# A change to a kernel

A Trainium2 kernel in raw Bass. Each change is traced through the code before it is run; then its result is given, and at the end why.

## The inputs

From the reference program:

~~~python
kernel_name = 'mk_flamingo_gated_d4_seqx_r4_a2a067'
~~~

The reference program's inputs, by name, type and shape:

~~~text
x: float32 [16, 128, 256]
ctx_1024: float32 [16, 128, 256]
fside_Bx1xSxS2_0: float32 [16, 1, 128, 128]
mask_BxSxS2_bk0: bool [16, 128, 128]
mask_BxS2_bk0: bool [16, 128]
g_xattn: float32 [4]
g_ffn: float32 [4]
L0_xattn_Wq: float32 [256, 256]
L0_xattn_bq: float32 [256]
L0_xattn_Wk: float32 [256, 256]
L0_xattn_bk: float32 [256]
L0_xattn_Wv: float32 [256, 256]
L0_xattn_bv: float32 [256]
L0_xattn_Wo: float32 [256, 256]
L0_xattn_bo: float32 [256]
L0_ffn_router_w: float32 [8, 256]
L0_ffn_gate_w: float32 [8, 704, 256]
L0_ffn_up_w: float32 [8, 704, 256]
L0_ffn_down_w: float32 [8, 256, 704]
L1_xattn_Wq: float32 [256, 256]
L1_xattn_bq: float32 [256]
L1_xattn_Wk: float32 [256, 256]
L1_xattn_bk: float32 [256]
L1_xattn_Wv: float32 [256, 256]
L1_xattn_bv: float32 [256]
L1_xattn_Wout: float32 [256, 256]
L1_xattn_bout: float32 [256]
L1_ffn_gate_w: float32 [8, 256]
L1_ffn_gate_bias: float32 [8]
L1_ffn_w1: float32 [8, 512, 256]
L1_ffn_w2: float32 [8, 256, 512]
L1_ffn_w3: float32 [8, 512, 256]
L1_ffn_sw1: float32 [512, 256]
L1_ffn_sw2: float32 [256, 512]
L1_ffn_sw3: float32 [512, 256]
L2_xattn_Wq: float32 [256, 256]
L2_xattn_bq: float32 [256]
L2_xattn_Wk: float32 [256, 256]
L2_xattn_bk: float32 [256]
L2_xattn_Wv: float32 [256, 256]
L2_xattn_bv: float32 [256]
L2_xattn_Wo: float32 [256, 256]
L2_xattn_bo: float32 [256]
L2_ffn_phi_w: float32 [2048, 256]
L2_ffn_phi_b: float32 [2048]
L2_ffn_expert_w: float32 [64, 256, 256]
L2_ffn_expert_b: float32 [64, 256]
L3_xattn_W_Q: float32 [256, 1024]
L3_xattn_W_K: float32 [256, 1024]
L3_xattn_W_V: float32 [256, 1024]
L3_xattn_W_O: float32 [1024, 256]
L3_ffn_Wq: float32 [256, 512]
L3_ffn_bq: float32 [512]
L3_ffn_bn_gamma: float32 [64]
L3_ffn_bn_beta: float32 [64]
L3_ffn_sub_key0: float32 [32, 32]
L3_ffn_sub_key1: float32 [32, 32]
L3_ffn_expert_down: float32 [256, 256]
L3_ffn_expert_up: float32 [256, 256]
~~~

## The kernel

This version passes the check below. Parts that the changes do not touch are left out, as marked.

~~~python
import numpy as np
import concourse.bass as bass
from concourse import mybir
F32, BF16, I32, U8 = mybir.dt.float32, mybir.dt.bfloat16, mybir.dt.int32, mybir.dt.uint8
ALU, ACT, AX = mybir.AluOpType, mybir.ActivationFunctionType, mybir.AxisListType
BYTES = {F32: 4, BF16: 2, I32: 4, U8: 1}
P = 128
B, S, D = 16, 128, 256
T = B * S
KD = D // P
HEADS = 16
EPS = 1e-5
SBUF_END = 229344
BIG = 2.0 ** 100
# ... lines 15 to 21 left out
QH, QD, NKEY, TOPK = 8, 64, 32, 4
class Signal:
    def __init__(self, semaphore, unit, start):
        self.semaphore, self.unit, self.start, self.value = semaphore, unit, start, start
    def up(self):
        self.value += self.unit
        return self.semaphore, self.unit
    def at(self, n):
        return self.semaphore, self.start + n * self.unit
    def now(self):
        return self.semaphore, self.value
class Core:
    def __init__(self, nc, d, out):
        self.nc, self.d, self.out = nc, d, out
        self.signals, self.retired, self.names = {}, [], 0
        self.floor, self.limit, self.at = nc.sbuf_base // 32 * 32 + 32, SBUF_END, 0
        self.ahead = {}
        self.banks = [nc.alloc_psum_tensor(f"bank{i}", [P, 512], F32).ap() for i in range(8)]
        self.freed = [None] * 8
        self.turns, self.turn_bank = 0, {}
        self.x = self.sb("x_residual", [P, B, D])
        self.xn = self.sb("x_normed", [P, B, D])
        self.xnT = self.sb("x_normed_T", [P, KD, T])
        self.ctxT = self.sb("context_T", [P, KD, T])
        self.ident = self.sb("identity", [P, P])
        self.ones = self.sb("ones", [P, P])
        self.before = self.sb("strictly_before", [P, P])
        self.neg_ident = self.sb("minus_identity", [P, P], BF16)
# ... lines 50 to 55 stand in the diff
        self.meanvar = self.sb("ln_mean_var", [P, B, 2])
        self.vareps = self.sb("ln_var_eps", [P, B])
        self.rstd = self.sb("ln_rstd", [P, B])
        self.vstep = self.named("vector_step")
        self.astep = self.named("scalar_step")
        self.gstep = self.named("gpsimd_step")
        self.consts = self.named("constants_set")
        self.gates_loaded = self.named("gates_loaded", 16)
        self.gates_set = self.named("gates_set")
        self.x_loaded = [self.named(f"x_loaded{i}", 16) for i in range(8)]
        self.ctx_loaded = [self.named(f"context_loaded{i}", 16) for i in range(4)]
        self.ln_var = self.named("ln_variance")
        self.ln_rstd = self.named("ln_rstd")
        self.xn_ready = self.named("x_normed")
        self.xn_turned = self.named("x_normed_turned")
        self.xnT_ready = self.named("x_normed_T")
        self.x_gated = self.named("x_with_output_bias")
# ... lines 73 to 84 left out
    def sb(self, name, shape, dtype=F32):
        ap, self.floor = self.place(name, shape, dtype, self.floor)
        return ap
# ... lines 88 to 90 left out
    def tmp(self, name, shape, dtype=F32):
        ap, self.at = self.place(name, shape, dtype, self.at)
# ... lines 93 to 95 left out
        return self.nc.dram_tensor(name, shape, dtype, kind="Internal").ap()
    def take(self, *banks):
        for event in {self.freed[i] for i in banks if self.freed[i]}:
            self.nc.tensor.wait_ge(*event)
        for i in banks:
            self.freed[i] = None
    def turn(self, key):
        i = self.turn_bank[key] = 6 + self.turns % 2
        self.turns += 1
        self.take(i)
        return i
    def transpose(self, out, in_):
        return self.nc.tensor.transpose(out, in_, self.ident)
    def ln_stats(self, b):
        v = self.nc.vector
        v.bn_stats(self.stats[:, b, :], self.x[:, b, :]).then_inc(*self.vstep.up())
        v.wait_ge(*self.vstep.now())
        v.bn_aggr(self.meanvar[:, b, :], self.stats[:, b, :]).then_inc(*self.ln_var.up())
    def ln_power(self, s, b):
        g = self.nc.gpsimd
        g.wait_ge(*self.ln_var.at(s * B + b + 1))
        g.tensor_scalar(self.vareps[:, b:b + 1], self.meanvar[:, b, 1:2], EPS, None, ALU.add).then_inc(*self.gstep.up())
        g.wait_ge(*self.gstep.now())
        g.tensor_tensor(self.rstd[:, b:b + 1], self.vareps[:, b:b + 1], self.half_power[:, 0:1],
                        ALU.pow).then_inc(*self.ln_rstd.up())
    def ln_apply(self, s, b):
        v = self.nc.vector
        v.wait_ge(*self.ln_rstd.at(s * B + b + 1))
        v.tensor_scalar(self.xn[:, b, :], self.x[:, b, :], self.meanvar[:, b, 0:1], self.rstd[:, b:b + 1],
                        ALU.subtract, ALU.mult).then_inc(*self.xn_ready.up())
    def ln_turn(self, s, b):
        t = self.nc.tensor
        i = self.turn(("ln", s, b))
        t.wait_ge(*self.xn_ready.at(s * B + b + 1))
        self.transpose(self.banks[i][:, 0:P], self.xn[:, b, 0:P])
        self.transpose(self.banks[i][:, P:2 * P], self.xn[:, b, P:2 * P]).then_inc(*self.xn_turned.up())
        self.freed[i] = self.xnT_ready.at(s * B + b + 1)
    def ln_keep(self, s, b):
        a = self.nc.scalar
        bank = self.banks[self.turn_bank["ln", s, b]]
        a.wait_ge(*self.xn_turned.at(s * B + b + 1))
        a.activation(self.xnT[:, :, b * P:(b + 1) * P], bank[:, 0:KD * P].rearrange("p (k t) -> p k t", k=KD),
                     ACT.Copy).then_inc(*self.xnT_ready.up())
    def update(self, b, y, gate):
        self.nc.vector.scalar_tensor_tensor(
            self.x[:, b, :], y, self.gates[:, gate:gate + 1], self.x[:, b, :], ALU.mult, ALU.add).then_inc(*self.vstep.up())
class Begin:
    s = 0
    def __init__(self, c):
        self.c = c
    def pool(self):
        c, g = self.c, self.c.nc.gpsimd
        for m, value in ((c.ident, 0.0), (c.identb, 0.0), (c.neg_ident, 0.0), (c.ones, 1.0), (c.onesb, 1.0),
                         (c.half_power, -0.5)):
            g.memset(m, value).then_inc(*c.consts.up())
        g.wait_ge(*c.consts.at(6))
        for m, value in ((c.ident, 1.0), (c.identb, 1.0), (c.neg_ident, -1.0)):
            g.affine_select(out=m, in_=m, compare_op=ALU.not_equal, fill=value, base=0,
                            pattern=[[-1, P]], channel_multiplier=1).then_inc(*c.consts.up())
        g.affine_select(out=c.before, in_=c.ones, compare_op=ALU.is_gt, fill=0.0, base=0,
                        pattern=[[1, P]], channel_multiplier=-1).then_inc(*c.consts.up())
    def dve(self):
        c, v = self.c, self.c.nc.vector
        v.wait_ge(*c.consts.at(10))
# ... lines 160 to 165 stand in the diff
    def act(self):
# ... lines 167 to 173 stand in the diff
    def sp(self):
        c, q = self.c, self.c.nc.sync
        q.dma_start(c.gates[:, 0:4], c.d["g_xattn"].to_broadcast([P, 4])).then_inc(*c.gates_loaded.up())
        q.dma_start(c.gates[:, 4:8], c.d["g_ffn"].to_broadcast([P, 4])).then_inc(*c.gates_loaded.up())
        self.load_x(0)
        self.load_x(2)
    def sp_rest(self):
        c, q = self.c, self.c.nc.sync
        for g in range(4):
            cols = slice(g * 4 * P, (g + 1) * 4 * P)
            q.dma_start(c.ctxT[:, :, cols], c.d["ctxT"][:, :, cols]).then_inc(*c.ctx_loaded[g].up())
            if g < 3:
                self.load_x(4 * g + 4)
                self.load_x(4 * g + 6)
    def tail_dve(self, k):
        c = self.c
        if k < B:
            if k % 2 == 0:
                c.nc.vector.wait_ge(*c.x_loaded[k // 2].at(1))
            c.ln_stats(k)
        if 2 <= k < B + 2:
            c.ln_apply(0, k - 2)
    def tail_pool(self, k):
        if k < B:
            self.c.ln_power(0, k)
    def tail_pe(self, k):
        if 2 <= k < B + 2:
            self.c.ln_turn(0, k - 2)
    def tail_act(self, k):
        if 2 <= k < B + 2:
            self.c.ln_keep(0, k - 2)
    def attention_may_begin(self, engine):
        pass
    def all_taken(self, engine):
        pass
class Attention:
    def __init__(self, c, layer, dk, group, scale, mask, tail, ahead):
        self.c, self.layer, self.dk, self.group, self.scale, self.mask = c, layer, dk, group, scale, mask
        self.tail, self.ahead = tail, ahead
        self.s = 2 * layer
        small = self.small = dk == 16
        self.bias = small
# ... lines 216 to 218 left out
        tok = self.tok = group * P
        c.at = c.floor
        t = c.tmp
        self.wq, self.wk, self.wv = t("wq", [P, KD, width]), t("wk", [P, KD, width]), t("wv", [P, KD, width])
        self.wo = t("wo", [P, tiles, D])
# ... lines 224 to 230 left out
            self.kT = [t("kT", [P, tiles, tok]) for _ in range(2)]
# ... lines 232 to 234 left out
        self.probs = [t("probsT", [P, 4, P]) for _ in range(4)]
        self.maxes = [t("row_max", [P, 2, 4], BF16) for _ in range(2)]
        self.recips = [t("recips", [P, HEADS]) for _ in range(2)]
        self.o_row = [t("attn_out", [P, HEADS, dk]) for _ in range(2)]
        self.o_col = [t("attn_outT", [P, tiles, P]) for _ in range(2)]
        if self.bias:
            self.bq, self.bk = t("bq", [P, tiles]), t("bk", [P, tiles])
# ... lines 242 to 254 left out
        sig = c.named
        self.weights_loaded = sig("attention_weights", 16)
        self.projected = sig("projected")
# ... lines 258 to 261 left out
        self.v_kept = sig("values")
        self.ones_set = sig("values_ones")
        self.scored, self.maxed = sig("scores_for_max"), sig("row_maxima")
        self.shifted, self.exped = sig("scores_less_max"), sig("probabilities")
        self.weighed, self.o_kept = sig("values_weighed"), sig("attention_normed")
        self.o_turned, self.o_col_kept = sig("attention_turned"), sig("attention_T")
        self.o_projected = sig("attention_projected")
        self.gbo_set = sig("gated_output_bias")
# ... lines 270 to 276 left out
    def projections(self, g):
        keys, queries = ([(g, kind, m) for m in range(self.tiles)] for kind in "kq")
        values = [(g, "v", (bi, h)) for bi in range(self.group) for h in range((self.width + 511) // 512)]
        if g:
            return keys + queries + values
        return keys + values + queries if self.layer else queries + keys + values
    def order_projections(self):
        groups, units = B // self.group, 2 * B
        self.first = self.projections(0)
        early = [x for x in self.projections(1) if x[1] != "q"] if self.small else []
        self.early = early
        self.behind = {u: [] for u in range(units + 9)}
        todo = []
        for u in range(units):
            b, pair = u // 2, u % 2
            if b % self.group == 0 and pair == 0:
                if b // self.group + 1 < groups:
                    todo = [x for x in self.projections(b // self.group + 1) if x not in early]
# ... lines 295 to 297 left out
        order = self.first + early + [x for u in range(units) for x in self.behind[u]]
        self.place_of = {x: i for i, x in enumerate(order)}
# ... lines 300 to 302 left out
    def operands(self, h, b, exact):
        g, bi = b // self.group, b % self.group
# ... lines 305 to 311 left out
    def pe_project(self, x):
        c, t, (g, kind, m) = self.c, self.c.nc.tensor, x
        tok, i = self.tok, self.c.turn((self.layer, x))
        bank = c.banks[i]
        if kind == "v":
            bi, half = m
            b = g * self.group + bi
            cols = min(self.width, 512)
# ... lines 320 to 327 left out
        src, w = (c.ctxT, self.wk) if kind == "k" else (c.xnT, self.wq)
# ... lines 329 to 340 left out
    def pe_scores_for_max(self, u):
# ... lines 342 to 349 left out
                t.wait_ge(*self.qb_kept.at(max(self.narrow_of[g, x, self.tiles - 1] for x in "qk") + 1))
# ... lines 351 to 367 left out
        c.freed[0] = c.freed[1] = self.maxed.at(u + 1)
    def pe_scores_for_exp(self, u, products):
# ... lines 370 to 389 left out
        c.freed[2] = c.freed[3] = self.exped.at(u + 1)
    def pe_times_v(self, u):
        c, t = self.c, self.c.nc.tensor
        b, pair = u // 2, u % 2
        g, bi = b // self.group, b % self.group
# ... lines 395 to 442 left out
        c.freed[i] = c.ln_var.at((self.s + 1) * B + b + 1)
    def pe(self):
        c, units = self.c, 2 * B
# ... lines 446 to 475 left out
        c, a, (g, kind, m) = self.c, self.c.nc.scalar, x
        bank = c.banks[c.turn_bank[self.layer, x]]
        tok, dst = self.tok, g % 2
# ... lines 479 to 520 left out
    def act_exp(self, u):
        c, a = self.c, self.c.nc.scalar
        a.wait_ge(*self.shifted.at(u + 1))
        if u >= 2:
            a.wait_ge(*self.weighed_at(u - 2))
        for j in range(2):
            a.activation(self.probs[2 * (u % 2) + j].rearrange("p h q -> p (h q)"), c.banks[2 + j],
                         ACT.Exp, scale=self.scale).then_inc(*(self.exped if j else c.astep).up())
    def act(self):
        c, units = self.c, 2 * B
# ... lines 531 to 553 left out
    def dve_project(self, x):
        c, v, (g, kind, m) = self.c, self.c.nc.vector, x
        bank = c.banks[c.turn_bank[self.layer, x]]
        tok, dst = self.tok, g % 2
        if kind == "v":
            if not self.bias:
                return
            bi = m[0]
# ... lines 562 to 572 left out
        y, part = self.raw[n % 2], self.parts[n // 2 % 2]
# ... lines 574 to 581 left out
    def dve_max(self, u):
        c, v = self.c, self.c.nc.vector
        v.wait_ge(*self.scored.at(u + 1))
        if u >= 2:
            v.wait_ge(*self.shifted.at(u - 1))
        for j in range(2):
            v.tensor_reduce(self.maxes[u % 2][:, j, :], c.banks[j].rearrange("p (h k) -> p h k", h=4),
                            AX.X, ALU.max).then_inc(*(self.maxed if j else c.vstep).up())
    def dve_normalize(self, b, r):
# ... lines 591 to 607 left out
    def dve_out(self, b):
        c, v = self.c, self.c.nc.vector
        i = c.turn_bank[self.layer, "out", b]
        v.wait_ge(*self.o_projected.at(b + 1))
        if self.bias:
            v.wait_ge(*c.x_gated.at(self.layer * B + b + 1))
        c.update(b, c.banks[i][:, 0:D], self.layer)
        v.wait_ge(*c.vstep.now())
        c.ln_stats(b)
    def dve(self):
        c, v, units = self.c, self.c.nc.vector, 2 * B
# ... lines 619 to 666 left out
    def pool_pair(self, b):
# ... lines 668 to 671 left out
        for n, dst in enumerate((self.r_q[i], self.r_k[i])):
# ... lines 673 to 680 left out
    def pool(self):
        c, g, units = self.c, self.c.nc.gpsimd, 2 * B
# ... lines 683 to 707 left out
    def sp_pair(self, b):
        c, q, i = self.c, self.c.nc.sync, b % 2
        if b >= 2:
            q.wait_ge(*self.pair_biased.at(b - 1))
            q.wait_ge(*self.any_set.at(b - 1))
        for n, (rel, keep) in enumerate((("rel", "keep"), ("relT", "keepT"))):
            q.dma_start(self.rel[i][n], c.d[rel][b]).then_inc(*self.pair_loaded[i].up())
            q.dma_start(self.keep[i][n], c.d[keep][b]).then_inc(*self.pair_loaded[i].up())
    def sp_store_parts(self, x):
        q, (g, kind, m) = self.c.nc.sync, x
        q.wait_ge(*self.lo_kept.at(self.narrow_of[x] + 1))
        if g >= 2:
            q.wait_ge(*self.stack_loaded[kind][g % 2].at(TERMS * (g // 2)))
        q.dma_start(self.parts_dram[kind][g % 2].rearrange("s (m p) c -> p s m c", p=P),
                    self.parts[self.narrow_of[x] // 2 % 2]).then_inc(*self.parts_stored[kind][g % 2].up())
    def sp_load_stack(self, kind, g):
        q, dk, i = self.c.nc.sync, self.dk, g % 2
        q.wait_ge(*self.parts_stored[kind][i].at(g // 2 + 1))
        if g >= 2:
            q.wait_ge(*self.weighed_at(2 * (g - 1) * self.group - 1))
        for s, which in enumerate(QPARTS if kind == "q" else KPARTS):
            q.dma_start(self.stack[kind][i][s * dk:(s + 1) * dk, :, :],
                        self.parts_dram[kind][i][which].rearrange("(d h) c -> d h c", d=dk)).then_inc(*self.stack_loaded[kind][i].up())
    def sp(self):
        c, q, d, units = self.c, self.c.nc.sync, self.c.d, 2 * B
        pre = f"L{self.layer}_"
# ... lines 734 to 738 left out
        for dst, src in loads:
            q.dma_start(dst, src).then_inc(*self.weights_loaded.up())
# ... lines 741 to 747 left out
        last = self.tiles - 1
# ... lines 749 to 759 left out
            self.sp_load_stack("k", 1)
        for u in range(units):
            if u == self.ahead_unit():
                self.tail.all_taken(q)
                self.ahead.ahead_sp()
            if self.mask == "pairs" and u % 2 == 1 and u // 2 + 3 < B:
                self.sp_pair(u // 2 + 3)
            if self.small:
                for x in self.behind[u - 1] if u else ():
                    if x[1] != "v" and x[2] == last:
                        self.sp_load_stack(x[1], x[0])
# ... lines 771 to 776 stand in the diff
        self.s = 2 * layer + 1
        self.shared = layer == 1
        self.gate = 4 + layer
        self.blocks = T * topk // P + experts - 1
        self.chunks = -(-inter // P)
        self.last_rows = inter - (self.chunks - 1) * P
        self.wide = KD * 2 * inter + self.chunks * D
        self.groups, n = [], 0
        while n < self.chunks:
            k = 2 if n + 2 < self.chunks or (n + 2 == self.chunks and self.last_rows == P) else 1
            self.groups.append(list(range(n, n + k)))
# ... lines 788 to 790 left out
        c.limit = SBUF_END - 512
# ... lines 792 to 796 left out
    def ahead_dve(self):
        if self.layer == 0:
            self.c.bias_parts.dve()
    def ahead_sp(self):
# ... lines 801 to 803 left out
        q.dma_start(self.router, c.d[f"L{self.layer}_router"]).then_inc(*self.router_loaded.up())
        if self.shared:
            q.dma_start(self.bias8, c.d["L1_gate_bias"].to_broadcast([P, 8])).then_inc(*self.router_loaded.up())
            q.dma_start(self.shared_w, c.d["L1_shared"]).then_inc(*self.shared_loaded.up())
    def begin(self, front):
        c, topk, blocks, sig = self.c, self.topk, self.blocks, self.c.named
        self.front = front
        c.at = c.floor
        c.limit = SBUF_END
# ... lines 813 to 815 left out
        self.attention_limit, c.limit = c.limit, min(c.limit, self.ahead_limit)
# ... lines 817 to 819 left out
        self.cols = [t("block_T", [P, KD, P]) for _ in range(2)]
# ... lines 821 to 825 left out
        self.zeros = t("zeros", [P, 2 * D])
# ... lines 827 to 852 left out
        c.limit = self.attention_limit
# ... lines 854 to 860 left out
        c.freed[o] = self.cols_kept.at(i + 1)
    def pe_up(self, s):
        c, t, inter = self.c, self.c.nc.tensor, self.inter
        kind, i = self.steps[s]
# ... lines 865 to 885 left out
    def pe_down(self, s):
        c, t = self.c, self.c.nc.tensor
        kind, i = self.steps[s]
# ... lines 889 to 897 left out
        c.freed[o] = self.y_kept.at(s + 1)
    def pe(self):
# ... lines 900 to 913 left out
        c.freed[0] = c.freed[1] = self.pos_set.at(self.topk)
        for s in range(len(self.steps) + 1):
            if s < len(self.steps):
                kind, i = self.steps[s]
# ... lines 918 to 929 left out
        for s, (kind, i) in enumerate(self.steps):
# ... lines 931 to 1043 left out
        kind, i = self.steps[s]
        bank = c.banks[4 + s % 2][:, 0:D]
# ... lines 1046 to 1139 left out
    def attention_may_begin(self, engine):
        engine.wait_ge(*self.y_kept.at(len(self.steps)))
        for i in range(self.blocks - 3, self.blocks):
            engine.wait_ge(*self.y_stored[i % 3].at(i // 3 + 1))
    def all_taken(self, engine):
        engine.wait_ge(*self.tile_done.at(B * self.topk))
# ... lines 1146 to 1161 left out
    def tail_pool(self, k):
        if k < B:
            for m in range((k + 7) * self.topk, min((k + 8) * self.topk, B * self.topk)):
                self.pool_gather(m)
            self.c.ln_power(self.s + 1, k)
    def tail_pe(self, k):
        if 2 <= k < B + 2:
            self.c.ln_turn(self.s + 1, k - 2)
    def tail_act(self, k):
        if 2 <= k < B + 2:
            self.c.ln_keep(self.s + 1, k - 2)
class BiasParts:
    def __init__(self, c):
        self.c = c
        c.limit = SBUF_END
        self.y, self.part = c.high("slot_bias", [ST, P]), c.high("slot_bias_parts", [ST, 3, P], BF16)
        self.dram = c.dram("phi_b_parts", [3, SLOTS], BF16)
        self.loaded, self.split, self.stored = (c.named("slot_bias_loaded", 16), c.named("slot_bias_split"),
                                                c.named("slot_bias_stored", 16))
# ... lines 1181 to 1189 left out
    def sp(self):
        c, q = self.c, self.c.nc.sync
        q.dma_start(self.y, c.d["phi_b"].rearrange("a (s p) -> (a s) p", p=P)).then_inc(*self.loaded.up())
        q.wait_ge(*self.split.at(1))
        q.dma_start(self.dram.rearrange("n (s p) -> s n p", p=P), self.part).then_inc(*self.stored.up())
        q.wait_ge(*self.stored.at(1))
class Soft:
    s = 5
    def __init__(self, c):
        self.c = c
        c.limit = SBUF_END
        self.phi, self.phi_at = c.high("phiT", [P, KD, SLOTS]), c.limit
        self.phib = c.high("phi_b_parts", [3, SLOTS], BF16)
        self.low = c.limit
        self.phi_loaded = c.named("phi_loaded", 16)
    def ahead_dve(self):
        pass
    def ahead_sp(self):
        q = self.c.nc.sync
        q.dma_start(self.phib, self.c.bias_parts.dram).then_inc(*self.phi_loaded.up())
        q.dma_start(self.phi, self.c.d["phiT"]).then_inc(*self.phi_loaded.up())
    def begin(self, front):
        c, sig, self.front = self.c, self.c.named, front
        self.group, self.nd, self.ne = 4, 6, 3
        c.at, c.limit = c.floor, self.low
# ... lines 1215 to 1229 left out
        c.limit = SBUF_END
        c.at = self.phi_at
        self.xtT = t("slots_normed_T", [P, KD, SLOTS])
        c.at = lg_at
        self.yt = t("slot_outputs", [P, ST, D])
        c.at = comb_at
        self.ew = [t("expert_w", [P, 4, KD, D]) for _ in range(self.ne)]
        c.at = disp_at
# ... lines 1238 to 1286 left out
        c.freed[o] = self.sums_kept.at(n + 1)
# ... lines 1288 to 1294 left out
        c.freed[i] = self.xtT_kept.at(s + 1)
# ... lines 1296 to 1306 left out
        c.freed[o] = self.yt_made.at(s + 1)
# ... lines 1308 to 1383 left out
    def dve_weights(self, b):
# ... lines 1385 to 1388 left out
        L, W = self.lg[b % 2], self.disp[b % self.nd]
# ... lines 1390 to 1418 left out
        target, src = self.acc[:, j:j + 2, :], c.banks[4 + n % 2].rearrange("p (s d) -> p s d", d=D)
# ... lines 1420 to 1523 left out
    def attention_may_begin(self, engine):
        engine.wait_ge(*self.c.xnT_ready.at((self.s + 2) * B))
    def all_taken(self, engine):
        pass
    def tail_pe(self, k):
        pass
    def tail_act(self, k):
        pass
    def tail_dve(self, k):
        pass
    def tail_pool(self, k):
        pass
class Peer:
# ... lines 1537 to 1540 left out
        c.limit, c.at = SBUF_END, c.floor
        t = c.tmp
        self.wq, self.down, self.up = t("wq", [P, KD, QH * QD]), t("downT", [P, KD, D]), t("up", [P, 2, D])
        self.bq, self.gamma, self.beta = t("bq", [P, self.QT]), t("gamma", [P, 1]), t("beta", [P, 1])
        self.keys = t("keys", [P, 32])
# ... lines 1546 to 1548 left out
    def ahead_dve(self):
        pass
# ... lines 1551 to 1564 left out
        c, sig, QT, NG = self.c, self.c.named, self.QT, self.NG
        c.at = self.weights_end
        t = c.tmp
        self.keysq, self.kn = t("keys_sq", [P, 32]), t("key_norm", [P, 1])
        self.kdiag, self.kT = t("keys_diag", [P, P]), t("keys_diag_T", [P, P])
# ... lines 1570 to 1590 left out
        self.q_made, self.q_kept, self.q_stat = sig("peer_queries"), sig("peer_queries_kept"), sig("query_stats")
# ... lines 1592 to 1629 left out
        c.freed[sbank] = self.s_kept.at(b + 1)
# ... lines 1631 to 1635 left out
        c.freed[nbank] = self.n_kept.at(b + 1)
    def pe_experts(self, b):
        t = self.c.nc.tensor
        bank = self.misc(("experts", b))
# ... lines 1640 to 1648 left out
        bank = self.misc(("out", b))
# ... lines 1650 to 1654 left out
    def pe(self):
# ... lines 1656 to 1668 left out
        bank = self.misc("keys")
# ... lines 1670 to 1674 left out
        bank = self.misc("moments")
# ... lines 1676 to 1703 left out
    def act(self):
# ... lines 1705 to 1707 left out
        for g in range(4):
            for m in range(QT):
                n = g * QT + m
                a.wait_ge(*self.q_made.at(n + 1))
                a.activation(self.q[:, m, g * 512:(g + 1) * 512], c.banks[n % 4], ACT.Identity,
                             bias=self.bq[:, m:m + 1]).then_inc(*self.q_kept.up())
# ... lines 1714 to 1820 left out
    def dve_out(self, b):
        c = self.c
        c.nc.vector.wait_ge(*self.out_made.at(b + 1))
        c.nc.vector.scalar_tensor_tensor(c.x[:, b, :], self.misc_bank(("out", b))[:, 0:D], c.gates[:, 7:8], c.x[:, b, :],
                                         ALU.mult, ALU.add).then_inc(*self.x_out.up())
# ... lines 1826 to 1834 left out
    def dve_rest(self, b):
# ... lines 1836 to 1840 left out
        v.tensor_reduce(self.restw[b % 2], halves[:, 0, :, D // NKEY:], AX.XY, ALU.add).then_inc(*self.rest_made.up())
# ... lines 1842 to 1854 left out
    def pool_norms(self, b):
        c, g = self.c, self.c.nc.gpsimd
        g.wait_ge(*self.n_kept.at(b + 1))
        g.tensor_tensor(self.inv[b % 2], self.inv[b % 2], c.half_power[:, 0:1].to_broadcast([P, self.NG]), ALU.pow).then_inc(*self.inv_made.up())
    def pool(self):
        c, g, NG, rows = self.c, self.c.nc.gpsimd, self.NG, D // NKEY
        spread = lambda m: m[:, :, None].to_broadcast([P, NG, NKEY])
        g.wait_ge(*self.front.o_projected.at(B))
# ... lines 1863 to 1871 left out
        for b in range(B):
# ... lines 1873 to 1876 left out
            g.tensor_tensor(self.ex, s, self.v8[:, :, 0:1].to_broadcast([P, NG, NKEY]), ALU.subtract).then_inc(*self.less_made.up())
# ... lines 1878 to 1880 left out
            g.tensor_tensor(s, s, spread(self.zsum), ALU.mult).then_inc(*self.w_made.up())
            halves = s.rearrange("p (h c) k -> p c h k", c=2)
            first = halves[:, 0, :, 0:rows][:, :, :, None].to_broadcast([P, QH, rows, NKEY])
# ... lines 1884 to 1887 left out
            g.tensor_tensor(prod.rearrange("p h (i j) -> p h i j", i=rows), first, second, ALU.mult).then_inc(*self.prod_made.up())
            last = prod[:, 0, D - 1:D]
            g.wait_ge(*self.prod_made.at(b + 1))
            g.wait_ge(*self.rest_made.at(b + 1))
            g.tensor_tensor(last, last, rest, ALU.add).then_inc(*self.prod_done.up())
    def sp(self):
        c, q = self.c, self.c.nc.sync
        for b in range(B):
            q.wait_ge(*self.x_out.at(b + 1))
            q.dma_start(c.out[b], c.x[:, b, :]).then_inc(*self.stored.up())
        q.wait_ge(*self.stored.at(B))
def emit(stage):
    stage.pe()
    stage.act()
    stage.dve()
    stage.pool()
    stage.sp()
def program(nc, d, out):
    c = Core(nc, d, out)
    begin = Begin(c)
# ... lines 1908 to 1926 stand in the diff
                 "sorted_x_zeroed", "block_rows_loaded0", "block_rows_loaded1", "block_rows_loaded2",
                 "block_rows_loaded3", "expert_w_loaded0", "expert_w_loaded1", "expert_w_loaded2", "expert_w_loaded3"]
    soft.begin(front)
    emit(soft)
    peer = Peer(c)
    front = Attention(c, 3, 64, 2, 0.125, "keys", soft, peer)
    peer.front = front
    emit(front)
    peer.begin()
    emit(peer)
def laid_out(x):
# ... lines 1938 to 1941 left out
    d["ctxT"] = rows(np.ascontiguousarray(a["ctx_1024"].reshape(T, D).T))
    d["mask_keys"] = a["mask_BxS2_bk0"].reshape(1, T)
    d["rel"] = a["fside_Bx1xSxS2_0"][:, 0]
    d["relT"] = np.ascontiguousarray(d["rel"].transpose(0, 2, 1))
    keep = a["mask_BxSxS2_bk0"]
    d["keep"] = keep
    d["keepT"] = np.ascontiguousarray(keep.transpose(0, 2, 1))
    for n, out_name in ((0, "o"), (1, "out"), (2, "o")):
        for name in ("q", "k", "v", out_name):
            w = a[f"L{n}_xattn_W{name}"]
# ... lines 1952 to 1960 stand in the diff
        d[f"L3_W{name.lower()}"] = rows(a[f"L3_xattn_W_{name}"])
    def experts(gate, up, down):
        n, inter, _ = gate.shape
        both = np.stack([gate, up], 1).reshape(n, 2, inter, KD, P).transpose(0, 4, 3, 1, 2).reshape(n, P, -1)
        chunks = -(-inter // P)
        low = np.zeros((n, chunks * P, D), down.dtype)
        low[:, :inter] = down.transpose(0, 2, 1)
        low = low.reshape(n, chunks, P, D).transpose(0, 2, 1, 3).reshape(n, P, -1)
        return np.concatenate([both, low], 2).reshape(n * P, -1)
    d["L0_experts"] = experts(a["L0_ffn_gate_w"], a["L0_ffn_up_w"], a["L0_ffn_down_w"])
# ... lines 1971 to 1997 left out
~~~

## The check

Each version is built for the chip and then run in the instruction-level simulator with its race detector on. The run must end, and the outputs must be finite and agree with the reference within bounds. A version can fail by a data race, a semaphore race, a deadlock, NaN or inf, wrong values, a read of memory that it has not written, or a refusal by the build. The simulator fills memory that was never written with NaN and refuses most reads of bytes that still belong to an earlier tile.

## Change 1, to the kernel above

~~~diff
--- before.py
+++ after.py
@@ -50,6 +50,7 @@
         self.identb = self.sb("identity_bf16", [P, P], BF16)
         self.onesb = self.sb("ones_bf16", [P, P], BF16)
         self.par = self.sb("lower_upper_half", [P, 2])
+        self.sixteens = self.sb("sixteen_of_64", [P, 4])
         self.gates = self.sb("gates", [P, 8])
         self.half_power = self.sb("minus_half", [P, B])
         self.stats = self.sb("ln_stats", [P, B, 6])
@@ -160,6 +161,8 @@
         halves = c.ident.rearrange("p (c r) -> p c r", c=2)
         for i in range(2):
             v.tensor_reduce(c.par[:, i:i + 1], halves[:, i, :], AX.X, ALU.add).then_inc(*c.consts.up())
+        v.tensor_reduce(c.sixteens, c.ident.rearrange("p (c i r) -> p i c r", c=2, i=4), AX.XY, ALU.add).then_inc(*c.consts.up())
+        v.wait_ge(*c.consts.at(13))
         v.wait_ge(*c.gates_set.at(1))
     def pe(self):
         self.c.nc.tensor.wait_ge(*self.c.consts.at(10))
@@ -167,7 +170,7 @@
         c, a = self.c, self.c.nc.scalar
         a.wait_ge(*c.gates_loaded.at(2))
         a.activation(c.gates, c.gates, ACT.Tanh).then_inc(*c.gates_set.up())
-        a.wait_ge(*c.consts.at(12))
+        a.wait_ge(*c.consts.at(13))
     def load_x(self, b):
         c = self.c
         c.nc.sync.dma_start(c.x[:, b:b + 2, :], c.d["x"][b:b + 2].rearrange("b s d -> s b d")).then_inc(*c.x_loaded[b // 2].up())
@@ -771,6 +774,384 @@
                 for x in self.behind[u]:
                     if x[1] != "v" and x[2] == last:
                         self.sp_store_parts(x)
+class SmallAttention:
+    def __init__(self, c, layer, mask, tail, ahead, limit):
+        self.c, self.layer, self.mask, self.tail, self.ahead = c, layer, mask, tail, ahead
+        self.s, self.group, self.scale = 2 * layer, 4, 0.25
+        self.tok = 4 * P
+        c.at, c.limit = c.floor, limit
+        t = c.tmp
+        self.wq, self.wk, self.wv = t("wq", [P, KD, D]), t("wk", [P, KD, D]), t("wv", [P, KD, D])
+        self.wo = t("wo", [P, KD, D])
+        self.bq, self.bk = t("bq", [P, KD]), t("bk", [P, KD])
+        self.bv, self.gbo = t("bv", [P, D]), t("gated_bo", [P, D])
+        self.bq4 = t("bq_of_one_head", [P, KD, 4])
+        self.ones2 = t("ones_of_two_heads", [P, 2, 32])
+        self.q4 = [t("queries_of_one_head", [P, KD, 4, self.tok]) for _ in range(2)]
+        self.kT = [t("keys_T", [P, KD, self.tok]) for _ in range(2)]
+        self.v2 = [t("values_of_two_heads", [P, self.group, HEADS, 32]) for _ in range(2)]
+        self.probs = [t("probsT", [P, 2, 4, P]) for _ in range(2)]
+        self.maxes = [t("row_max", [P, 2, 4], BF16) for _ in range(2)]
+        self.recips = t("recips", [P, KD * P])
+        self.o_col = [t("attn_outT", [P, KD, P]) for _ in range(2)]
+        if mask:
+            self.rel = [[t("rel", [P, P]) for _ in range(2)] for _ in range(2)]
+            self.keep = [[t("keep", [P, P], U8) for _ in range(2)] for _ in range(2)]
+            self.neg, self.kept = t("neg", [P, P]), t("kept", [P, P])
+            self.r_q = [t("bias_qk", [P, P], BF16) for _ in range(2)]
+            self.r_k = [t("bias_kq", [P, P]) for _ in range(2)]
+        sig = c.named
+        self.weights_loaded = sig("attention_weights", 16)
+        self.set_up = sig("attention_tables")
+        self.projected = sig("projected")
+        self.q_kept, self.k_kept, self.v_kept = sig("queries"), sig("keys"), sig("values")
+        self.scored, self.maxed = sig("scores_for_max"), sig("row_maxima")
+        self.shifted, self.exped = sig("scores_less_max"), sig("probabilities")
+        self.weighed, self.o_kept = sig("values_weighed"), sig("attention_normed")
+        self.o_projected = sig("attention_projected")
+        self.gbo_set = sig("gated_output_bias")
+        if mask:
+            self.pair_loaded = [sig(f"pair_loaded{i}", 16) for i in range(2)]
+            self.pair_biased = sig("pair_bias")
+        self.order_projections()
+    def projections(self, g):
+        keys, queries = ([(g, kind, m) for m in range(KD)] for kind in "kq")
+        values = [(g, "v", bi) for bi in range(self.group)]
+        if g:
+            return keys + queries + values
+        return keys + values + queries if self.layer else queries + keys + values
+    def order_projections(self):
+        groups, units = B // self.group, 2 * B
+        self.first = self.projections(0)
+        self.early = [x for x in self.projections(1) if x[1] != "q"]
+        self.behind = {u: [] for u in range(units + 8)}
+        for g in range(groups - 1):
+            todo = [x for x in self.projections(g + 1) if x not in self.early]
+            for n, x in enumerate(todo):
+                self.behind[2 * self.group * g + 1 + n * (2 * self.group - 2) // len(todo)].append(x)
+        order = self.first + self.early + [x for u in range(units) for x in self.behind[u]]
+        self.place_of = {x: i for i, x in enumerate(order)}
+        self.count_of = {}
+        for kind in "qkv":
+            self.count_of.update({x: i + 1 for i, x in enumerate(x for x in order if x[1] == kind)})
+    def keeper(self, x):
+        return {"q": self.q_kept, "k": self.k_kept, "v": self.v_kept}[x[1]].at(self.count_of[x])
+    def pe_project(self, x):
+        c, t, (g, kind, m) = self.c, self.c.nc.tensor, x
+        i = c.turn((self.layer, x))
+        bank = c.banks[i]
+        c.freed[i] = self.keeper(x)
+        if kind == "v":
+            b = g * self.group + m
+            if self.layer == 0 and b % 4 == 0:
+                t.wait_ge(*c.ctx_loaded[b // 4].at(1))
+            for k in range(KD):
+                mm = t.matmul(bank[:, 0:D], c.ctxT[:, k, b * P:(b + 1) * P], self.wv[:, k, :], start=k == 0, stop=k == KD - 1)
+            mm.then_inc(*self.projected.up())
+            return
+        src, w = (c.ctxT, self.wk) if kind == "k" else (c.xnT, self.wq)
+        if kind == "q":
+            t.wait_ge(*c.xnT_ready.at(self.s * B + (g + 1) * self.group))
+        elif self.layer == 0:
+            t.wait_ge(*c.ctx_loaded[g].at(1))
+        for k in range(KD):
+            mm = t.matmul(bank, w[:, k, m * P:(m + 1) * P], src[:, k, g * self.tok:(g + 1) * self.tok],
+                          start=k == 0, stop=k == KD - 1)
+        mm.then_inc(*self.projected.up())
+    def pe_scores_for_max(self, u):
+        c, t = self.c, self.c.nc.tensor
+        b, m = u // 2, u % 2
+        g, ts = b // self.group, slice(b % self.group * P, (b % self.group + 1) * P)
+        if b % self.group == 0 and m == 0:
+            t.wait_ge(*self.keeper((g, "q", KD - 1)))
+            t.wait_ge(*self.keeper((g, "k", KD - 1)))
+        if self.mask and m == 0:
+            t.wait_ge(*self.pair_biased.at(b + 1))
+        c.take(0, 1)
+        if self.mask:
+            for j in range(2):
+                t.matmul(c.banks[j].rearrange("p (h k) -> p h k", h=4), c.identb,
+                         self.r_q[b % 2][:, None, :].to_broadcast([P, 4, P]), start=True, stop=False, skip_group_check=True)
+        for i in range(4):
+            for j in range(2):
+                r = slice(64 * j, 64 * j + 64)
+                mm = t.matmul(c.banks[j][:, i * P:(i + 1) * P], self.q4[g % 2][r, m, i, ts], self.kT[g % 2][r, m, ts],
+                              start=not self.mask and i == 0, stop=True, skip_group_check=True)
+        mm.then_inc(*self.scored.up())
+        c.freed[0] = c.freed[1] = self.maxed.at(u + 1)
+    def pe_scores_for_exp(self, u):
+        c, t = self.c, self.c.nc.tensor
+        b, m = u // 2, u % 2
+        g, ts = b // self.group, slice(b % self.group * P, (b % self.group + 1) * P)
+        c.take(2, 3)
+        if self.mask:
+            for j in range(2):
+                t.matmul(c.banks[2 + j].rearrange("p (h q) -> p h q", h=4), c.ident,
+                         self.r_k[b % 2][:, None, :].to_broadcast([P, 4, P]), start=True, stop=False, skip_group_check=True)
+        t.wait_ge(*self.maxed.at(u + 1))
+        for j in range(2):
+            for i in range(4):
+                t.matmul(c.banks[2 + j][:, i * P:(i + 1) * P], self.maxes[u % 2][:, j, i:i + 1].to_broadcast([P, P]), c.neg_ident,
+                         start=not self.mask and i == 0, stop=False, skip_group_check=True)
+        for j in range(2):
+            r = slice(64 * j, 64 * j + 64)
+            mm = t.matmul(c.banks[2 + j].rearrange("p (h q) -> p h q", h=4), self.kT[g % 2][r, m, ts], self.q4[g % 2][r, m, :, ts],
+                          start=False, stop=True, skip_group_check=True)
+        mm.then_inc(*self.shifted.up())
+        c.freed[2] = c.freed[3] = self.exped.at(u + 1)
+    def pe_times_v(self, u):
+        c, t = self.c, self.c.nc.tensor
+        b, m = u // 2, u % 2
+        g, bi = b // self.group, b % self.group
+        o = 4 + b % 2
+        if u == 0:
+            t.wait_ge(*self.set_up.at(6))
+        if m == 0:
+            c.take(o)
+            t.wait_ge(*self.keeper((g, "v", bi)))
+        t.wait_ge(*self.exped.at(u + 1))
+        for part in range(2):
+            cols = slice((2 * part + m) * P, (2 * part + m + 1) * P)
+            for ab in range(2):
+                for j in range(4):
+                    h = 8 * m + 2 * j + ab
+                    w = self.ones2[:, ab, :] if part else self.v2[g % 2][:, bi, h, :]
+                    mm = t.matmul(c.banks[o][32 * j:32 * j + 32, cols], w, self.probs[u % 2][:, j // 2, 2 * (j % 2) + ab, :],
+                                  start=m == 0 and part == 0 and ab == 0, stop=ab == 1, skip_group_check=True)
+        mm.then_inc(*self.weighed.up())
+        if m == 1:
+            c.freed[o] = self.o_kept.at(b + 1)
+    def pe_out_project(self, b):
+        c, t = self.c, self.c.nc.tensor
+        i = c.turn((self.layer, "out", b))
+        t.wait_ge(*self.o_kept.at(b + 1))
+        for x in range(KD):
+            mm = t.matmul(c.banks[i][:, 0:D], self.o_col[b % 2][:, x, :], self.wo[:, x, :], start=x == 0, stop=x == KD - 1)
+        mm.then_inc(*self.o_projected.up())
+        c.freed[i] = c.ln_var.at((self.s + 1) * B + b + 1)
+    def pe(self):
+        c, units = self.c, 2 * B
+        c.nc.tensor.wait_ge(*self.weights_loaded.at(8))
+        k = 0
+        for x in self.first:
+            if x[1:] == ("q", 0):
+                for k in range(self.group + 2):
+                    self.tail.tail_pe(k)
+                k += 1
+            self.pe_project(x)
+        for x in self.early:
+            self.pe_project(x)
+        for u in range(units + 8):
+            if u >= 7 and u % 2 == 1 and u // 2 - 3 < B:
+                c.ln_turn(self.s + 1, u // 2 - 3)
+            for _ in range(2):
+                self.tail.tail_pe(k)
+                k += 1
+            if u < units:
+                self.pe_scores_for_max(u)
+            if 2 <= u <= units + 1:
+                self.pe_times_v(u - 2)
+            if 1 <= u <= units:
+                self.pe_scores_for_exp(u - 1)
+            for x in self.behind[u]:
+                self.pe_project(x)
+            if u >= 4 and u % 2 == 0 and u // 2 - 2 < B:
+                self.pe_out_project(u // 2 - 2)
+    def act_project(self, x):
+        c, a, (g, kind, m) = self.c, self.c.nc.scalar, x
+        if kind == "v":
+            return
+        bank = c.banks[c.turn_bank[self.layer, x]]
+        a.wait_ge(*self.projected.at(self.place_of[x] + 1))
+        if g >= 2:
+            a.wait_ge(*self.shifted.at(2 * (g - 1) * self.group))
+        if kind == "k":
+            a.activation(self.kT[g % 2][:, m, :], bank, ACT.Identity, bias=self.bk[:, m:m + 1]).then_inc(*self.k_kept.up())
+            return
+        for i in range(4):
+            a.activation(self.q4[g % 2][:, m, i, :], bank, ACT.Identity, scale=c.sixteens[:, i:i + 1],
+                         bias=self.bq4[:, m, i:i + 1]).then_inc(*(self.q_kept if i == 3 else c.astep).up())
+    def act_exp(self, u):
+        c, a = self.c, self.c.nc.scalar
+        a.wait_ge(*self.shifted.at(u + 1))
+        if u >= 2:
+            a.wait_ge(*self.weighed.at(u - 1))
+        for j in range(2):
+            a.activation(self.probs[u % 2][:, j].rearrange("p h q -> p (h q)"), c.banks[2 + j],
+                         ACT.Exp, scale=self.scale).then_inc(*(self.exped if j else c.astep).up())
+    def act(self):
+        c, units = self.c, 2 * B
+        self.tail.attention_may_begin(c.nc.scalar)
+        c.nc.scalar.wait_ge(*self.weights_loaded.at(8))
+        c.nc.scalar.wait_ge(*self.set_up.at(6))
+        k = 0
+        for x in self.first:
+            if x[1:] == ("q", 0):
+                for k in range(self.group + 2):
+                    self.tail.tail_act(k)
+                k += 1
+            self.act_project(x)
+        for x in self.early:
+            self.act_project(x)
+        for u in range(units + 8):
+            if u >= 7 and u % 2 == 1 and u // 2 - 3 < B:
+                c.ln_keep(self.s + 1, u // 2 - 3)
+            for _ in range(2):
+                self.tail.tail_act(k)
+                k += 1
+            if 1 <= u <= units:
+                self.act_exp(u - 1)
+            for x in self.behind[u]:
+                self.act_project(x)
+    def dve_project(self, x):
+        c, v, (g, kind, bi) = self.c, self.c.nc.vector, x
+        if kind != "v":
+            return
+        bank = c.banks[c.turn_bank[self.layer, x]]
+        v.wait_ge(*self.projected.at(self.place_of[x] + 1))
+        if g >= 2:
+            v.wait_ge(*self.weighed.at(2 * (g - 1) * self.group))
+        apart = self.v2[g % 2][:, bi].rearrange("p (j a) (x d) -> p j (a x) d", a=2, d=16)[:, :, 0:4:3, :]
+        v.tensor_tensor(apart, bank[:, 0:D].rearrange("p (j a d) -> p j a d", a=2, d=16),
+                        self.bv.rearrange("p (j a d) -> p j a d", a=2, d=16), ALU.add).then_inc(*self.v_kept.up())
+    def dve_max(self, u):
+        c, v = self.c, self.c.nc.vector
+        v.wait_ge(*self.scored.at(u + 1))
+        if u >= 2:
+            v.wait_ge(*self.shifted.at(u - 1))
+        for j in range(2):
+            last = j == 1 and not self.mask
+            v.tensor_reduce(self.maxes[u % 2][:, j, :], c.banks[j].rearrange("p (h k) -> p h k", h=4),
+                            AX.X, ALU.max).then_inc(*(self.maxed if last else c.vstep).up())
+        if self.mask:
+            v.wait_ge(*c.vstep.now())
+            v.tensor_scalar(self.maxes[u % 2], self.maxes[u % 2], -BIG / 2, None, ALU.max).then_inc(*self.maxed.up())
+    def dve_normalize(self, b):
+        c, v = self.c, self.c.nc.vector
+        bank = c.banks[4 + b % 2]
+        v.wait_ge(*self.weighed.at(2 * b + 2))
+        if b >= 2:
+            v.wait_ge(*self.o_projected.at(b - 1))
+        sums = bank[:, KD * P:2 * KD * P]
+        if self.mask:
+            v.tensor_scalar(self.recips, sums, 1e-30, None, ALU.max).then_inc(*c.vstep.up())
+            v.wait_ge(*c.vstep.now())
+            sums = self.recips
+        v.reciprocal(self.recips, sums).then_inc(*c.vstep.up())
+        v.wait_ge(*c.vstep.now())
+        v.tensor_tensor(self.o_col[b % 2].rearrange("p t q -> p (t q)"), bank[:, 0:KD * P], self.recips,
+                        ALU.mult).then_inc(*self.o_kept.up())
+    def dve_out(self, b):
+        c, v = self.c, self.c.nc.vector
+        i = c.turn_bank[self.layer, "out", b]
+        v.wait_ge(*self.o_projected.at(b + 1))
+        v.wait_ge(*c.x_gated.at(self.layer * B + b + 1))
+        c.update(b, c.banks[i][:, 0:D], self.layer)
+        v.wait_ge(*c.vstep.now())
+        c.ln_stats(b)
+    def dve(self):
+        c, v, units = self.c, self.c.nc.vector, 2 * B
+        self.tail.attention_may_begin(v)
+        v.wait_ge(*self.weights_loaded.at(8))
+        for m in range(KD):
+            v.tensor_scalar(self.bq4[:, m, :], c.sixteens, self.bq[:, m:m + 1], None, ALU.mult).then_inc(*self.set_up.up())
+        v.tensor_scalar(self.gbo, self.gbo, c.gates[:, self.layer:self.layer + 1], None, ALU.mult).then_inc(*self.gbo_set.up())
+        k = 0
+        for x in self.first:
+            if x[1:] == ("q", 0):
+                for k in range(self.group + 2):
+                    self.tail.tail_dve(k)
+                k += 1
+            self.dve_project(x)
+        for x in self.early:
+            self.dve_project(x)
+        for u in range(units + 8):
+            if u >= 6 and u % 2 == 0 and u // 2 - 3 < B:
+                c.ln_apply(self.s + 1, u // 2 - 3)
+            for _ in range(2):
+                self.tail.tail_dve(k)
+                k += 1
+            if u == 12:
+                self.ahead.ahead_dve()
+            if u < units:
+                self.dve_max(u)
+            if 2 <= u <= units + 1 and u % 2 == 1:
+                self.dve_normalize(u // 2 - 1)
+            for x in self.behind[u]:
+                self.dve_project(x)
+            if u >= 4 and u % 2 == 0 and u // 2 - 2 < B:
+                self.dve_out(u // 2 - 2)
+    def pool_pair(self, b):
+        c, g, i = self.c, self.c.nc.gpsimd, b % 2
+        g.wait_ge(*self.pair_loaded[i].at(4 * (b // 2 + 1)))
+        if b >= 2:
+            g.wait_ge(*self.shifted.at(2 * (b - 2) + 2))
+        for n, dst in enumerate((self.r_q[i], self.r_k[i])):
+            g.tensor_scalar(self.neg, self.keep[i][n], BIG, -BIG, ALU.mult, ALU.add).then_inc(*c.gstep.up())
+            g.tensor_copy(self.kept, self.keep[i][n]).then_inc(*c.gstep.up())
+            g.wait_ge(*c.gstep.now())
+            g.tensor_tensor(self.rel[i][n], self.rel[i][n], self.kept, ALU.mult).then_inc(*c.gstep.up())
+            g.wait_ge(*c.gstep.now())
+            g.tensor_tensor(dst, self.rel[i][n], self.neg, ALU.add).then_inc(*(self.pair_biased if n else c.gstep).up())
+            if n == 0:
+                g.wait_ge(*c.gstep.now())
+    def pool(self):
+        c, g, units = self.c, self.c.nc.gpsimd, 2 * B
+        self.tail.attention_may_begin(g)
+        g.memset(self.ones2, 0.0).then_inc(*c.gstep.up())
+        for m in self.v2:
+            zeros = m.rearrange("p b (j a) c -> p b j (a c)", a=2)[:, :, :, 16:48]
+            g.memset(zeros, 0.0).then_inc(*self.set_up.up())
+        g.wait_ge(*c.gstep.now())
+        g.memset(self.ones2[:, 0, 0:16], 1.0).then_inc(*self.set_up.up())
+        g.memset(self.ones2[:, 1, 16:32], 1.0).then_inc(*self.set_up.up())
+        k = 0
+        for x in self.first:
+            if x[1:] == ("q", 0):
+                for k in range(self.group + 2):
+                    self.tail.tail_pool(k)
+                k += 1
+        if self.mask:
+            self.pool_pair(0)
+        for u in range(units + 8):
+            for _ in range(2):
+                self.tail.tail_pool(k)
+                k += 1
+            if u >= 4 and u % 2 == 0 and u // 2 - 2 < B:
+                b = u // 2 - 2
+                g.wait_ge(*c.xn_ready.at(self.s * B + b + 1))
+                if b == 0:
+                    g.wait_ge(*self.gbo_set.at(1))
+                g.tensor_tensor(c.x[:, b, :], c.x[:, b, :], self.gbo, ALU.add).then_inc(*c.x_gated.up())
+                c.ln_power(self.s + 1, b)
+            if self.mask and u < units and u % 2 == 1 and u // 2 + 1 < B:
+                self.pool_pair(u // 2 + 1)
+    def sp_pair(self, b):
+        c, q, i = self.c, self.c.nc.sync, b % 2
+        if b >= 2:
+            q.wait_ge(*self.pair_biased.at(b - 1))
+        for n, (rel, keep) in enumerate((("rel", "keep"), ("relT", "keepT"))):
+            q.dma_start(self.rel[i][n], c.d[rel][b]).then_inc(*self.pair_loaded[i].up())
+            q.dma_start(self.keep[i][n], c.d[keep][b]).then_inc(*self.pair_loaded[i].up())
+    def sp(self):
+        c, q, d, units = self.c, self.c.nc.sync, self.c.d, 2 * B
+        pre = f"L{self.layer}_"
+        self.tail.attention_may_begin(q)
+        for dst, src in ((self.wk, d[pre + "Wk"]), (self.wv, d[pre + "Wv"]), (self.wq, d[pre + "Wq"]), (self.wo, d[pre + "Wo"]),
+                         (self.bq, d[pre + "bq"]), (self.bk, d[pre + "bk"]),
+                         (self.bv, d[pre + "bv"].to_broadcast([P, D])), (self.gbo, d[pre + "bo"].to_broadcast([P, D]))):
+            q.dma_start(dst, src).then_inc(*self.weights_loaded.up())
+        if self.layer == 0:
+            self.tail.sp_rest()
+        if self.mask:
+            for b in range(3):
+                self.sp_pair(b)
+        for u in range(units):
+            if u == 12:
+                self.tail.all_taken(q)
+                self.ahead.ahead_sp()
+            if self.mask and u % 2 == 1 and u // 2 + 3 < B:
+                self.sp_pair(u // 2 + 3)
 class Moe:
     def __init__(self, c, layer, experts, inter, topk):
         self.c, self.layer, self.experts, self.inter, self.topk = c, layer, experts, inter, topk
@@ -1908,19 +2289,17 @@
     emit(begin)
     c.bias_parts = BiasParts(c)
     moe0 = Moe(c, 0, E0, I0, 1)
-    front = Attention(c, 0, 16, 4, 0.25, None, begin, moe0)
+    front = SmallAttention(c, 0, False, begin, moe0, c.limit)
     emit(front)
     moe0.begin(front)
     emit(moe0)
     moe1 = Moe(c, 1, E1, I1, 2)
-    c.limit = moe0.attention_limit
-    front = Attention(c, 1, 16, 4, 0.25, "pairs", moe0, moe1)
+    front = SmallAttention(c, 1, True, moe0, moe1, moe0.attention_limit)
     emit(front)
     moe1.begin(front)
     emit(moe1)
     soft = Soft(c)
-    c.limit = min(c.limit, moe1.attention_limit)
-    front = Attention(c, 2, 16, 4, 0.25, None, moe1, soft)
+    front = SmallAttention(c, 2, False, moe1, soft, moe1.attention_limit)
     emit(front)
     c.retired = ["route_tables", "router_logits", "router_prob", "picks", "ranks", "block_experts", "token_places",
                  "block_turned", "block_T", "gate_and_up", "silu", "hidden", "down", "block_out", "experts_added",
@@ -1952,9 +2331,6 @@
             short = name[0]
             w = w if n == 0 else w.T
             b = a[f"L{n}_xattn_b{name}"]
-            if short in "qk":
-                w = w.reshape(D, HEADS, -1).transpose(0, 2, 1).reshape(D, D)
-                b = np.ascontiguousarray(b.reshape(HEADS, -1).T).reshape(D)
             d[f"L{n}_W{short}"] = rows(np.ascontiguousarray(w))
             d[f"L{n}_b{short}"] = column(b) if short in "qk" else b[None]
     for name in "QKVO":
~~~

### Trace

1. Hunks in order.
   - `Core` gains the SBUF tile `sixteens` [P,4].
   - `Begin.dve` adds one reduce on `consts` and a wait at 13. `Begin.act` waits 13 instead of 12.
   - `SmallAttention` is new: tiles q4, kT, v2, ones2, bq4, probs, maxes, recips and o_col, plus the pair tiles. It uses banks 0-1 (max), 2-3 (exp), 4-5 (values and sums) and 6-7 (turns), with signals such as `set_up`, `weighed` and `o_kept`.
   - `program` uses it for layers 0-2 with explicit limits.
   - `laid_out` drops the (d h) reorder of Wq, Wk, bq and bk.

2. Constants. Pool raises `consts` 6+3+1=10 times and DVE raises it 2+1, giving 13. The view "p (c i r) -> p i c r" has r=16, so the XY reduce gives sixteens[p,i]=1 exactly when (p%64)//16==i. ACT raises `gates_set` before it waits for 13, and DVE waits for `gates_set` only after its three increments. No cycle forms. ACT's and DVE's later reads of sixteens both follow a wait for 13.

3. Head mapping. With the reorder gone, feature 128m+p belongs to head 8m+p//16. In half j, `q4[:,m,i]` keeps head 8m+4j+i: the scale is `sixteens[:, i]` and the bias is `bq4[:, m, i]`, which is sixteens times bq. Bank j, block i therefore holds that head, and so does `probs[:, j, i]`. `pe_times_v` reads `probs[:, j//2, 2*(j%2)+ab]`, which is head 8m+4(j//2)+2(j%2)+ab = 8m+2j+ab, equal to its `h`. Output partition 32j+16ab+d is feature 16(2j+ab)+d, the head-major order of Wo's rows. The mapping is consistent.

4. Are the zero halves of v2 right? "(a x)" sliced `0:4:3` picks a0x0 and a1x1. Pool zeros columns 16:48 of each 64, which are a0x1 and a1x0. Together they fill each pair, and their bytes are disjoint. Pool waits for the whole `ones2` memset before writing its ones. `set_up` gets 2 (DVE, KD) + 2 (v2) + 2 (ones) = 6. PE waits for 6 before unit 0's product, and ACT waits for 6 before reading bq4. Every wait is on the full total, so the mixture of engines does not matter.

5. PSUM bits in bank 4+b%2. The Trainium skill's PSUM page says that `first_mm` clears the 2 KiB bank only on the quadrants written. For m=0, part=0, ab=0, each j starts its own quadrant once, and ab=1 accumulates. Columns 256:384 then meet clear bits and overwrite, and ab=1 adds. For m=1, columns 128:256 and 384:512 do the same. The next start in that bank follows `c.take(o)`, freed by `o_kept`.
   In banks 0-3 without a mask, start comes only at i==0. The other blocks overwrite on clear bits, and the final exp product adds. With a mask, the full-width identity matmul starts the bank. The 64-row tiles of j=0 and j=1 write different banks, so row tiles do not meet in one bank.

6. Projection order. `behind` for g=0 has two queries at u=1 and 4. For g=1 the eight items fall at u=9,9,10,11,12,12,13,14, and g=2 repeats this at 17. Each group is done before unit 8(g+1). The first queries follow tails 0..5, so four blocks are turned. By u=1, k has reached 9, so eight are turned before group 1's queries. WAR: group 2's keys at u=9 wait shifted 8, raised by PE at u=8. Values at u=12 wait weighed 8, raised at u=9. Both waits come from earlier PE trips.

7. Normalisation loop.
   - u=3 normalises b=0 (weighed 2, PE u=3).
   - u=4 projects it and runs `dve_out(0)`.
   - u=6 applies and u=7 turns.
   - Last block 15: normalise at u=33, project at 34, apply at 36, turn at 37, all inside 40 trips.

   Do LN counts of s and s+1 cross? Tail statistics end with k=15 at u=4, before `dve_out(0)` in that trip. Tail apply ends with k=17 at u=5, before u=6. Pool has the same order. The counts stay separate.

8. Could the turning banks deadlock? At u=4 PE takes tails 14 and 15, a query, then the output. Each third take waits for ACT's keep or projection, which ACT reaches without waiting for that take. The output bank waits for `ln_var` from `dve_out(b)`. That needs `x_gated(b)`, which Pool raises at the same u after `xn_ready`, long met. No cycle appears.

9. Mask path. `pool_pair(b)` writes r_q and r_k after shifted 2(b-1), so both readers of pair b-2 are done. PE waits pair_biased b+1; its increment rides on r_k, and r_q was waited for through gstep. Could the next pair overwrite `neg` while the last add reads it? Pool page: no barrier stands between Pool instructions. An `ln_power` with its gstep wait falls between pairs (tails at u=0..4, then each even u). SP's reload waits pair_biased b-1, and `pair_loaded[i]` counts four per pair with no two pairs of one parity in flight.
   A fully masked row gives a maximum clamped to -2^99, exp 0, sum clamped to 1e-30, result 0. `rel` enters before the 0.25 scale, as in the passing code.

10. Same-engine reads on DVE. Reduces into `maxes` are waited for before the clamp, clamp before reciprocal, reciprocal before multiply. Each tensor op has at most one PSUM tensor input. ACT's four q4 writes signal on the last; the ScalarE queue is strict FIFO as the skill's TensorE page states, and the bank is freed by that same event. Output starts at 0/32/64/96 are the legal column tiles.

11. Space. Each new attention takes about: q4 32 KiB, v2 16, kT 8, probs 8, weights 8, small tiles 5, and with the mask pair tiles 5; near 82 KiB above a floor near 83 KiB. That is about 165 of 224 KiB. The limit values from `Moe.begin` are left out, as is the size of phi. Layer 2 no longer takes the minimum with Soft's low mark. An overlap would need phi to reach down some 60 KiB, which `phiT` at KD*SLOTS*4 bytes does only for several thousand slots.

12. Handover to Moe and Soft. They get `front`. What they read from it is left out. `o_projected`, `o_kept` and `x_gated` survive. Tiles last read by PE or DVE are covered by the last `o_projected`. `gbo`, read by Pool for block 15, is ordered by `x_gated` and then `ln_var`. An early Moe write at its new address cannot be excluded or shown from the printed lines. The retired list names only Moe signals, so it finds what it needs.

13. Weighing. No printed line shows a fault. The riskiest new access is the PE product over v2 and ones2 into a bank shared by quadrants. It is closed by `set_up.at(6)`, the v keeper and one start per quadrant. What remains is unseen: limits and use of `front`. The forecast is a pass.

Verdict before the run: it passes the check (chance of passing: 77 in 100).

### Result

The version passed the check. It also gave the right result on a Trainium2 chip.

## Why change 1 passed

A near version read memory that it had not written, or went out of bounds:

~~~text
RuntimeError: Attempt to read data for sbuf tensor ln_rstd_18_66 (id: 23) accessed memory that's uninitialized
~~~

From that version to this one:

~~~diff
--- before.py
+++ after.py
@@ -1115,4 +1115,7 @@
             self.pool_pair(0)
         for u in range(units + 8):
+            for _ in range(2):
+                self.tail.tail_pool(k)
+                k += 1
             if u >= 4 and u % 2 == 0 and u // 2 - 2 < B:
                 b = u // 2 - 2
@@ -1122,7 +1125,4 @@
                 g.tensor_tensor(c.x[:, b, :], c.x[:, b, :], self.gbo, ALU.add).then_inc(*c.x_gated.up())
                 c.ln_power(self.s + 1, b)
-            for _ in range(2):
-                self.tail.tail_pool(k)
-                k += 1
             if self.mask and u < units and u % 2 == 1 and u // 2 + 1 < B:
                 self.pool_pair(u // 2 + 1)
~~~

The easiest place to break is the shared `ln_rstd` count. `ln_apply(s, b)` waits `ln_rstd.at(s * B + b + 1)`, so Pool must raise it in block order, with all 16 of index s before any of s+1.

In `SmallAttention.pool`, tails 0 to 5 run first. Trips u=0 to 3 run tails 6 to 13, and u=4 runs 14 and 15. Only then comes `c.ln_power(self.s + 1, 0)`. The loop `self.tail.tail_pool(k)` at the head of the trip keeps that order.

The near version had the loop after the output block. At u=4, DVE's tails 14 and 15 need only the `rstd` columns of blocks 12 and 13, so `dve_out(0)` can finish. Pool then ran `ln_power(s + 1, 0)` as the fifteenth increment. At u=5 DVE's `ln_apply(0, 14)` waits for 15. That increment can satisfy it while `self.rstd[:, 14:15]` has not been written. The message names tensor `ln_rstd` as uninitialized. It names no instruction, so layer 0 block 14 is the likely read.

The deciding rule comes from the code: a count tells how many increments arrived, not which block made them. The message confirms the unwritten read.

The trace in hindsight. The forecast was right. Step 7 decided it: it asked whether LN counts of s and s+1 cross and closed with "Pool has the same order". That holds: Pool's last tail with work, k=15, precedes the u=4 output block. It placed the last tail applies at u=5, but it did not name `ln_rstd` or say that they would take a wrong increment if Pool's order changed, and step 13 ranked another access as riskiest.

Step 8 is false in "waits for ACT's keep or projection": a value's bank is freed by `v_kept`, which DVE raises in `dve_project`.

Steps 11 and 12 rested partly on left-out lines: the limits and size of phi, and Moe's use of `front`. The passing simulator and chip results settle the handover for these inputs; they prove no general space margin.

To carry over. When two normalisation passes share one counting semaphore, list the producer engine's increments across the trip where the old tail and the new pass meet, and check that the old pass's last block is raised before the new pass's first.
